# A change to a kernel

A Trainium2 kernel in raw Bass. Each change is traced through the code before it is run; then its result is given, and at the end why.

## The inputs

The reference program's inputs, by name, type and shape:

~~~text
dense_ctx: float32 [512, 16]
ids: int32 [512, 32]
tbl_0: float32 [1250, 32]
tbl_1: float32 [1250, 32]
tbl_2: float32 [1000, 32]
tbl_3: float32 [1000, 32]
tbl_4: float32 [1000, 32]
tbl_5: float32 [1000, 32]
tbl_6: float32 [12500, 32]
tbl_7: float32 [1250, 32]
tbl_8: float32 [125000, 32]
tbl_9: float32 [1000, 32]
tbl_10: float32 [1250, 32]
tbl_11: float32 [1250, 32]
tbl_12: float32 [125000, 32]
tbl_13: float32 [125000, 32]
tbl_14: float32 [1000, 32]
tbl_15: float32 [1250, 32]
tbl_16: float32 [1250, 32]
tbl_17: float32 [1250, 32]
tbl_18: float32 [1000, 32]
tbl_19: float32 [12500, 32]
tbl_20: float32 [12500, 32]
tbl_21: float32 [1000, 32]
tbl_22: float32 [1250, 32]
tbl_23: float32 [1000, 32]
tbl_24: float32 [12500, 32]
tbl_25: float32 [1250, 32]
tbl_26: float32 [1250, 32]
tbl_27: float32 [1000, 32]
tbl_28: float32 [1000, 32]
tbl_29: float32 [12500, 32]
tbl_30: float32 [125000, 32]
tbl_31: float32 [1000, 32]
W_top1: float32 [145, 512]
b_top1: float32 [512]
W_top2: float32 [512, 256]
b_top2: float32 [256]
W_top3: float32 [256, 1]
L0_rec_W0: float32 [128, 1024]
L0_rec_b0: float32 [128]
L0_rec_W1: float32 [128, 2048]
L0_rec_b1: float32 [128]
L0_rec_W2: float32 [1, 2048]
L0_rec_b2: float32 [1]
~~~

## The kernel

This version passes the check below.

~~~python
from contextlib import ExitStack
import concourse.bass as bass
from concourse import mybir
F32 = mybir.dt.float32
I32 = mybir.dt.int32
ALU = mybir.AluOpType
ACT = mybir.ActivationFunctionType
AX = mybir.AxisListType
B, F, D = 512, 32, 32
H = 64
O = 2 * H
NDENSE = 16
U1, U2 = 512, 256
P = 128
NT = B // P
DC = 8
KC = D // DC
NCH = NT * KC
C = P * DC
HC = C // 2
Q4 = C // 4
G4 = P // F
NS = F // G4
SLO = NS // 2
RING = 4
PAIRS0 = SLO // 2
PAIRS1 = 2 * NS // 2
PAIRS = PAIRS0 + PAIRS1
XQR = 4
def build(nc, tables, ids, dense_t, w0a, w0b, w0r, w1, w2, bias_cin, b2, wt1a, wt1b, bt1, wt2, bt2, wt3,
          ident_in, ones_in, mask_in, y_out):
    scratch = nc.dram_tensor("x_fields", (NCH, 2 * F, C), F32).ap()
    with ExitStack() as ctx:
        def sb(name, shape, dt=F32):
            return ctx.enter_context(nc.sbuf_tensor(name, shape, dt))
        def ps(name, shape):
            return ctx.enter_context(nc.psum_tensor(name, shape, F32))
        def sem(name):
            return ctx.enter_context(nc.semaphore(name))
        ids_sb = sb("ids_sb", [P, F], I32)
        gathered = sb("gathered", [P, F, D])
        emb = sb("emb", [P, D, G4, F])
        x4 = sb("x4", [P, 2, C])
        xs_lo = sb("xs_lo", [P, 2, SLO, C])
        xs_hi = sb("xs_hi", [P, 2, SLO, C])
        x16 = sb("x16", [F, 2, C])
        xq = sb("xq", [P, XQR, Q4])
        hid = sb("hid", [P, 2, 2, C])
        prod = sb("prod", [P, RING, 2, C])
        prod16 = sb("prod16", [2 * F, HC])
        direct = sb("direct", [P, 2, C])
        h1 = sb("h1", [P, C])
        qprod = sb("qprod", [P, Q4])
        z2 = sb("z2", [4, KC, Q4])
        dsum = sb("dsum", [P, KC, P])
        z2sum = sb("z2sum", [4, F])
        feat = sb("feat", [P, B])
        feat_small = sb("feat_small", [4 + NDENSE, B])
        hid1 = x4[:].rearrange("p s (i b) -> p (s i) b", b=B)
        hid2 = hid[:, 0, 0, :].rearrange("p (i b) -> p i b", b=B)
        y_sb = sb("y_sb", [P, NT])
        w0_sb = sb("w0_sb", [P, SLO, O])
        w0b_sb = prod[:, RING - 1, 0, 0:SLO * O].rearrange("p (t o) -> p t o", o=O)
        w0r_sb = sb("w0r_sb", [2 * F, O])
        w1_sb = sb("w1_sb", [P, NS, 2, O])
        w2_sb = sb("w2_sb", [P, F])
        bias_sb = sb("bias_sb", [P, 2])
        b2_sb = sb("b2_sb", [4, 1])
        wt1a_sb = sb("wt1a_sb", [P, U1])
        wt1b_sb = sb("wt1b_sb", [4 + NDENSE, U1])
        bt1_sb = sb("bt1_sb", [P, U1 // P])
        wt2_sb = sb("wt2_sb", [P, U1 // P, U2])
        bt2_sb = sb("bt2_sb", [P, U2 // P])
        wt3_sb = sb("wt3_sb", [P, U2 // P])
        ident = sb("ident", [P, P])
        ones = sb("ones", [P, 4])
        mask = sb("mask", [4, 4, F])
        z0_ps = ps("z0_ps", [P, 2, HC])
        z1_ps = ps("z1_ps", [P, 2, HC])
        t_ps = ps("t_ps", [P, DC // 2, P])
        q_ps = ps("q_ps", [P, 512])
        s_ps = ps("s_ps", [P, 512])
        s_w = sem("w_loaded")
        s_ids = sem("ids_loaded")
        s_gather = sem("rows_gathered")
        s_emb = sem("emb_ready")
        s_t = sem("transposed")
        s_x4 = sem("x4_ready")
        s_store = [sem(f"x_stored{i}") for i in range(2)]
        s_lo = [sem(f"lo_loaded{i}") for i in range(2)]
        s_hi = [sem(f"hi_loaded{i}") for i in range(2)]
        s_x16 = [sem(f"x16_loaded{i}") for i in range(2)]
        s_xq = [sem(f"xq_loaded{i}") for i in range(XQR)]
        s_fold = sem("w0_folded")
        s_prod = sem("prod_ready")
        s_used = sem("prod_used")
        s_p16 = sem("prod16_ready")
        s_p16u = sem("prod16_used")
        s_hid = sem("hid_ready")
        s_z0e = sem("z0_copied")
        s_z1e = sem("z1_copied")
        s_q = sem("q_ready")
        s_qp = sem("qprod_ready")
        s_s = sem("s_ready")
        s_z2 = sem("z2_ready")
        s_dsum = sem("dsum_ready")
        s_z2s = sem("z2sum_ready")
        s_feat = sem("feat_ready")
        s_m1 = sem("tower1_ready")
        s_m1e = sem("tower1_copied")
        s_m2 = sem("tower2_ready")
        s_m2e = sem("tower2_copied")
        s_y = sem("y_ready")
        s_ye = sem("y_copied")
        s_out = sem("y_stored")
        s_apart = sem("waits_apart")
        def pairs0(g, r, i):
            return i if isinstance(g, int) and KC * g + r == 0 else PAIRS * (KC * g + r - 1) + PAIRS0 + i
        def pairs1(g, r, i):
            last = isinstance(g, int) and KC * g + r == NCH - 1
            return PAIRS * (KC * g + r) + PAIRS0 + i + (0 if last else PAIRS0)
        def ring0(g, r, i):
            return (pairs0(0, r, i) if isinstance(g, int) and g == 0 else PAIRS * (r - 1) + PAIRS0 + i) % RING
        def ring1(g, r, i):
            return (pairs1(g, r, i) if isinstance(g, int) else pairs1(0, r, i)) % RING
        def wait_apart(eng, semaphore, value):
            eng.wait_ge(semaphore, value)
            eng.sem_inc(s_apart, 1)
        block = ctx.enter_context(nc.Block())
        def stages(eng, stage):
            stage(0, 0)
            stage(0, 1)
            with eng.Fori(0, NT - 1) as g:
                for r in range(2, 2 + KC):
                    stage(g, r)
            stage(NT - 1, 2)
            stage(NT - 1, 3)
        def after(g, r):
            last = isinstance(g, int) and g == NT - 1
            return not (isinstance(g, int) and g == 0 and r == 0), not (last and r == 3), not last
        @block.gpsimd
        def _(pool):
            def gather(g, first):
                pool.dma_start(ids_sb[:], ids[bass.ds(g, 1), :, :].rearrange("t p f -> (t p) f")).then_inc(s_ids, 16)
                wait_apart(pool, s_ids, 16 * (g + 1))
                if not first:
                    wait_apart(pool, s_emb, KC * g)
                for f in range(F):
                    pool.indirect_dma_start(
                        out=gathered[:, f, :], out_offset=None, in_=tables[f],
                        in_offset=bass.IndirectOffsetOnAxis(ap=ids_sb[:, f:f + 1], axis=0),
                    ).then_inc(s_gather, 16)
                wait_apart(pool, s_gather, 16 * F * (g + 1))
                if not first:
                    wait_apart(pool, s_t, 2 * KC * g)
                for k in range(KC):
                    src = gathered[:, :, DC * k:DC * k + DC].rearrange("p f d -> p d f")
                    pool.tensor_copy(emb[:, DC * k:DC * k + DC, :, :],
                                     src.unsqueeze(2).broadcast_to([P, DC, G4, F])).then_inc(s_emb, 1)
            gather(0, True)
            with pool.Fori(1, NT) as g:
                gather(g, False)
        @block.sync
        def _(sp):
            def spread(g, k):
                c = KC * g + k
                p = k % 2
                first = isinstance(g, int)
                wait_apart(sp, s_x4, 2 * (c + 1))
                sp.dma_start(scratch[bass.ds(c, 1), :, :].rearrange("a m n -> (a m) n"),
                             x4[0:2 * F, p, :]).then_inc(s_store[p], 16)
                wait_apart(sp, s_store[p], 16 * ((KC // 2) * g + k // 2 + 1))
                src = scratch[bass.ds(c, 1), :, :].rearrange("a m n -> (a m) n")
                if not first or k >= 2:
                    wait_apart(sp, s_prod, pairs1(g, k - 2, PAIRS1 // 2))
                for q in range(G4):
                    for t in range(SLO):
                        sp.dma_start(xs_lo[F * q:F * q + F, p, t, :],
                                     src[q + G4 * t:q + G4 * t + F, :]).then_inc(s_lo[p], 16)
                if not first or k >= 2:
                    wait_apart(sp, s_p16, 2 * (c - 1))
                sp.dma_start(x16[:, p, :], src[F // 2:F // 2 + F, :]).then_inc(s_x16[p], 16)
                if not first:
                    wait_apart(sp, s_qp, c - 3)
                for j in range(4):
                    sp.dma_start(xq[F * j:F * j + F, k, :],
                                 src[0:F, Q4 * j:Q4 * j + Q4]).then_inc(s_xq[k], 16)
                if not first or k >= 2:
                    wait_apart(sp, s_prod, pairs1(g, k - 2, PAIRS1))
                for q in range(G4):
                    for t in range(SLO):
                        at = q + G4 * (SLO + t)
                        sp.dma_start(xs_hi[F * q:F * q + F, p, t, :],
                                     src[at:at + F, :]).then_inc(s_hi[p], 16)
            for k in range(KC):
                spread(0, k)
            with sp.Fori(1, NT) as g:
                for k in range(KC):
                    spread(g, k)
            sp.wait_ge(s_ye, 1)
            sp.dma_start(y_out.rearrange("(p t) o -> p (t o)", t=NT), y_sb[:]).then_inc(s_out, 16)
            sp.wait_ge(s_out, 16)
        @block.scalar
        def _(act):
            loads = [(ident[:], ident_in), (w0_sb[:], w0a), (w0b_sb, w0b), (w0r_sb[:], w0r),
                     (bias_sb[:], bias_cin), (w1_sb[:], w1), (w2_sb[H:P, :], w2), (b2_sb[:], b2),
                     (ones[:], ones_in), (mask[:], mask_in), (feat_small[4:4 + NDENSE, :], dense_t),
                     (wt1a_sb[:], wt1a), (wt1b_sb[:], wt1b), (bt1_sb[:], bt1), (wt2_sb[:], wt2),
                     (bt2_sb[:], bt2), (wt3_sb[:], wt3)]
            for dst, src in loads:
                act.dma_start(dst, src).then_inc(s_w, 16)
            def copy_x(g, r, half):
                c = KC * g + r
                act.wait_ge(s_t, 2 * c + half + 1)
                if half == 0 and not (isinstance(g, int) and g == 0 and r < 2):
                    act.wait_ge(s_p16, 2 * (c - 1))
                    act.wait_ge(s_store[r % 2], 16 * ((KC // 2) * g + r // 2))
                dst = x4[:, r % 2, :].rearrange("p (b d) -> p b d", d=DC)
                nc.scalar.activation(dst[:, :, half * DC // 2:(half + 1) * DC // 2],
                                     t_ps[:].rearrange("p d b -> p b d"), ACT.Copy).then_inc(s_x4, 1)
            def copy_z0(g, r):
                c = KC * g + r
                s = r % 2
                act.wait_ge(s_p16u, c + 1)
                if not (isinstance(g, int) and g == 0 and r < 2):
                    act.wait_ge(s_prod, pairs1(g, r - 2, PAIRS1))
                z = z0_ps[:].rearrange("p h n -> p (h n)")
                def relu(out, lo, n):
                    return nc.scalar.activation(out, z[lo:lo + n, :], ACT.Relu, bias=bias_sb[lo:lo + n, 0:1])
                relu(hid[0:H, s, 0, :], 0, H)
                relu(hid[H:P, s, 0, :], 0, H)
                for q in range(G4):
                    last = relu(hid[F * q:F * q + F, s, 1, :], F * ((q + 1) % 2), F)
                last.then_inc(s_hid, 1)
                if not (isinstance(g, int) and g == 0 and r < 2):
                    act.wait_ge(s_dsum, c - 1)
                relu(direct[H:P, s, :], H, H).then_inc(s_z0e, 1)
            def copy_z1(g, r):
                c = KC * g + r
                act.wait_ge(s_used, pairs1(g, r, PAIRS1))
                z = z1_ps[:].rearrange("p h n -> p (h n)")
                nc.scalar.activation(direct[0:H, r % 2, :], z[0:H, :], ACT.Relu, bias=bias_sb[0:H, 1:2])
                if after(g, r)[0]:
                    act.wait_ge(s_q, c)
                nc.scalar.activation(h1[H:P, :], z[H:P, :], ACT.Relu, bias=bias_sb[H:P, 1:2]).then_inc(s_z1e, 1)
            def copy_z2(g, r):
                c = KC * g + r
                act.wait_ge(s_s, c + 1)
                if r % KC == 0 and not (isinstance(g, int) and g == 0 and r == 0):
                    act.wait_ge(s_z2s, g + r // KC)
                nc.scalar.activation(z2[:, r % KC, :], s_ps[0:4, 0:Q4], ACT.Relu,
                                     bias=b2_sb[:, 0:1]).then_inc(s_z2, 1)
            def stage(g, r):
                before, next1, next2 = after(g, r)
                if next2:
                    copy_x(g, r + 2, 0)
                if next1:
                    copy_z0(g, r + 1)
                if next2:
                    copy_x(g, r + 2, 1)
                if before:
                    copy_z2(g, r - 1)
                copy_z1(g, r)
            act.wait_ge(s_w, 16 * len(loads))
            for r in range(2):
                copy_x(0, r, 0)
                copy_x(0, r, 1)
            copy_z0(0, 0)
            stages(act, stage)
            copy_z2(NT - 1, KC - 1)
            for i in range(U1 // P):
                act.wait_ge(s_m1, i + 1)
                bank = (z0_ps, z1_ps)[i // 2][:, i % 2, :]
                nc.scalar.activation(hid1[:, i, :], bank, ACT.Relu, bias=bt1_sb[:, i:i + 1]).then_inc(s_m1e, 1)
            for i in range(U2 // P):
                act.wait_ge(s_m2, i + 1)
                bank = (t_ps[:].rearrange("p d b -> p (d b)"), q_ps[:])[i]
                nc.scalar.activation(hid2[:, i, :], bank, ACT.Relu, bias=bt2_sb[:, i:i + 1]).then_inc(s_m2e, 1)
            act.wait_ge(s_y, 1)
            nc.scalar.activation(y_sb[:], s_ps[:, 0:NT], ACT.Copy).then_inc(s_ye, 1)
        @block.vector
        def _(dve):
            dve.wait_ge(s_w, 16 * 17)
            for at in ((slice(F, 2 * F), slice(0, 1)), (slice(2 * F, P), slice(0, 1)), (slice(0, P), slice(1, SLO))):
                dve.tensor_tensor(w0_sb[at[0], at[1], :], w0_sb[at[0], at[1], :], w0b_sb[at[0], at[1], :],
                                  ALU.add).then_inc(s_fold, 1)
            def pair(n, to, x0, x1):
                if not isinstance(n, int) or n >= RING:
                    dve.wait_ge(s_used, n - RING + 1)
                dve.tensor_tensor(prod[:, to, :, :], x0.unsqueeze(1).broadcast_to([P, 2, C]), x1,
                                  ALU.mult).then_inc(s_prod, 1)
            def layer0(g, r):
                c = KC * g + r
                s = r % 2
                dve.wait_ge(s_x4, 2 * (c + 1))
                dve.wait_ge(s_lo[s], 16 * G4 * SLO * ((KC // 2) * g + r // 2 + 1))
                for i in range(PAIRS0):
                    pair(pairs0(g, r, i), ring0(g, r, i), x4[:, s, :], xs_lo[:, s, 2 * i:2 * i + 2, :])
                dve.wait_ge(s_x16[s], 16 * ((KC // 2) * g + r // 2 + 1))
                if not (isinstance(g, int) and g == 0 and r == 0):
                    dve.wait_ge(s_p16u, c)
                for j in range(2):
                    last = dve.tensor_tensor(prod16[F * j:F * j + F, :], x4[0:F, s, HC * j:HC * j + HC],
                                             x16[:, s, HC * j:HC * j + HC], ALU.mult)
                    last.then_inc(s_p16, 1)
            def layer1(g, r, i):
                c = KC * g + r
                s = r % 2
                t = 2 * (i // 2)
                half = ((KC // 2) * g + r // 2 + 1)
                if i == 0:
                    dve.wait_ge(s_hid, c + 1)
                if i == PAIRS1 // 2:
                    dve.wait_ge(s_hi[s], 16 * G4 * SLO * half)
                xs = xs_lo[:, s, t:t + 2, :] if t < SLO else xs_hi[:, s, t - SLO:t - SLO + 2, :]
                pair(pairs1(g, r, i), ring1(g, r, i), hid[:, s, i % 2, :], xs)
            def sum_direct(g, r):
                c = KC * g + r
                dve.wait_ge(s_z1e, c + 1)
                k = r % KC
                dve.tensor_reduce(dsum[:, k, :], direct[:, r % 2, :].rearrange("p (b d) -> p b d", d=DC),
                                  AX.X, ALU.add).then_inc(s_dsum, 1)
                if k == KC - 1:
                    dve.wait_ge(s_dsum, c + 1)
                    gb = g + r // KC
                    dve.tensor_reduce(feat[:, bass.ts(gb, P)], dsum[:].rearrange("p k b -> p b k"),
                                      AX.X, ALU.add).then_inc(s_feat, 1)
            def layer2(g, r):
                c = KC * g + r
                dve.wait_ge(s_q, c + 1)
                dve.wait_ge(s_xq[r % KC], 64 * (g + r // KC + 1))
                if not (isinstance(g, int) and g == 0 and r == 0):
                    dve.wait_ge(s_s, c)
                dve.tensor_tensor(qprod[:], q_ps[:, 0:Q4], xq[:, r % KC, :], ALU.mult).then_inc(s_qp, 1)
            def sum_z2(g, r):
                gb = g + r // KC
                dve.wait_ge(s_z2, KC * (gb + 1))
                dve.tensor_reduce(z2sum[:], z2[:].rearrange("p k (b d) -> p b k d", d=DC),
                                  AX.XY, ALU.add).then_inc(s_z2s, 1)
                dve.wait_ge(s_z2s, gb + 1)
                dve.tensor_tensor(feat_small[0:4, bass.ts(gb, P)].rearrange("p (j b) -> p j b", j=4),
                                  z2sum[:].unsqueeze(1).broadcast_to([4, 4, F]), mask[:],
                                  ALU.mult).then_inc(s_feat, 1)
            def stage(g, r):
                before, next1, _ = after(g, r)
                if next1:
                    layer0(g, r + 1)
                for i in range(PAIRS1):
                    layer1(g, r, i)
                    if i == 3 and before:
                        sum_direct(g, r - 1)
                    if i == 2 and before and (r - 2) % KC == KC - 1 and not (isinstance(g, int) and g == 0):
                        sum_z2(g, r - 2)
                    if i == 5 and before:
                        layer2(g, r - 1)
            layer0(0, 0)
            stages(dve, stage)
            sum_direct(NT - 1, KC - 1)
            layer2(NT - 1, KC - 1)
            sum_z2(NT - 1, KC - 1)
        @block.tensor
        def _(pe):
            def transposes(g, r, half):
                c = KC * g + r
                pe.wait_ge(s_emb, c + 1)
                if half or not (isinstance(g, int) and g == 0 and r == 0):
                    pe.wait_ge(s_x4, 2 * c + half)
                for i in range(DC // 2):
                    d = DC * (r % KC) + half * DC // 2 + i
                    last = pe.transpose(t_ps[:, i, :], emb[:, d, :, :].rearrange("p q f -> p (q f)"),
                                        ident[:])
                last.then_inc(s_t, 1)
            def matmuls(n, at, out, weights, start, stop):
                pe.wait_ge(s_prod, n + 1)
                for j in range(2):
                    for half in range(2):
                        last = pe.matmul(out[:, half, :], weights[j],
                                         prod[:, at, j, HC * half:HC * half + HC],
                                         start=start and j == 0, stop=stop and j == 1)
                last.then_inc(s_used, 1)
                return last
            def layer0(g, r):
                c = KC * g + r
                if not (isinstance(g, int) and g == 0 and r == 0):
                    pe.wait_ge(s_z0e, c)
                for i in range(PAIRS0):
                    matmuls(pairs0(g, r, i), ring0(g, r, i), z0_ps, [w0_sb[:, 2 * i + j, :] for j in range(2)], i == 0, False)
                pe.wait_ge(s_p16, 2 * (c + 1))
                for half in range(2):
                    rows = slice(F * half, F * half + F)
                    last = pe.matmul(z0_ps[:, half, :], w0r_sb[rows, :], prod16[rows, :],
                                     start=False, stop=True)
                last.then_inc(s_p16u, 1)
            def layer2_q(g, r):
                c = KC * g + r
                pe.wait_ge(s_z1e, c + 1)
                if not (isinstance(g, int) and g == 0 and r == 0):
                    wait_apart(pe, s_qp, c)
                for j in range(4):
                    last = pe.matmul(q_ps[F * j:F * j + F, 0:Q4], w2_sb[H:P, :], h1[H:P, Q4 * j:Q4 * j + Q4],
                                     start=True, stop=True)
                last.then_inc(s_q, 1)
            def layer2_sum(g, r):
                c = KC * g + r
                pe.wait_ge(s_qp, c + 1)
                if not (isinstance(g, int) and g == 0 and r == 0):
                    pe.wait_ge(s_z2, c)
                pe.matmul(s_ps[0:4, 0:Q4], ones[:], qprod[:], start=True, stop=True).then_inc(s_s, 1)
            def stage(g, r):
                before, next1, next2 = after(g, r)
                if next2:
                    transposes(g, r + 2, 0)
                if next1:
                    layer0(g, r + 1)
                if next2:
                    transposes(g, r + 2, 1)
                c = KC * g + r
                if before:
                    pe.wait_ge(s_z1e, c)
                for i in range(PAIRS1):
                    t = 2 * (i // 2)
                    matmuls(pairs1(g, r, i), ring1(g, r, i), z1_ps, [w1_sb[:, t + j, i % 2, :] for j in range(2)],
                                   i == 0, i == PAIRS1 - 1)
                    if i == 2 and before:
                        layer2_q(g, r - 1)
                    if i == 6 and before:
                        layer2_sum(g, r - 1)
            pe.wait_ge(s_w, 16 * 17)
            pe.wait_ge(s_fold, 3)
            for r in range(2):
                transposes(0, r, 0)
                transposes(0, r, 1)
            layer0(0, 0)
            stages(pe, stage)
            layer2_q(NT - 1, KC - 1)
            layer2_sum(NT - 1, KC - 1)
            pe.wait_ge(s_feat, 2 * NT)
            pe.wait_ge(s_z0e, NCH)
            for i in range(U1 // P):
                bank = (z0_ps, z1_ps)[i // 2][:, i % 2, :]
                pe.matmul(bank, wt1a_sb[:, P * i:P * i + P], feat[:], start=True, stop=False)
                pe.matmul(bank, wt1b_sb[:, P * i:P * i + P], feat_small[:], start=False, stop=True).then_inc(s_m1, 1)
            for i in range(U2 // P):
                bank = (t_ps[:].rearrange("p d b -> p (d b)"), q_ps[:])[i]
                for k in range(U1 // P):
                    if i == 0:
                        pe.wait_ge(s_m1e, k + 1)
                    last = pe.matmul(bank, wt2_sb[:, k, P * i:P * i + P], hid1[:, k, :],
                                     start=(k == 0), stop=(k == U1 // P - 1))
                last.then_inc(s_m2, 1)
            pe.wait_ge(s_m2e, U2 // P)
            for t in range(NT):
                for k in range(U2 // P):
                    last = pe.matmul(s_ps[:, t:t + 1], hid2[:, k, P * t:P * t + P], wt3_sb[:, k:k + 1],
                                     start=(k == 0), stop=(k == U2 // P - 1))
            last.then_inc(s_y, 1)
def kernel(**inputs):
    import numpy as np
    import concourse.bacc as bacc
    from concourse.bass_utils import run_bass_kernel_spmd
    a = {k: np.asarray(v) for k, v in inputs.items()}
    l = np.arange(F)
    q = np.arange(G4)[:, None]
    w0 = a["L0_rec_W0"].reshape(O, F, F)
    m = (l + q + G4 * np.arange(NS)[:, None, None]) % F
    mo = m[:SLO].transpose(1, 2, 0)
    ll = np.broadcast_to(l[None, :, None], mo.shape)
    w0a = w0[:, ll, mo].transpose(1, 2, 3, 0).reshape(P, SLO, O)
    w0b = w0[:, mo, ll].transpose(1, 2, 3, 0).reshape(P, SLO, O)
    w0r = w0[:, l, (l + F // 2) % F].T
    w1 = a["L0_rec_W1"].reshape(O, H, F)
    order = np.r_[H:O, 0:H]
    mm = np.broadcast_to(m.transpose(1, 2, 0)[..., None], (G4, F, NS, 2))
    hh = F * ((q[:, :, None, None] + np.arange(2)) % 2) + l[None, :, None, None]
    w1t = w1[order][:, np.broadcast_to(hh, mm.shape), mm].transpose(1, 2, 3, 4, 0).reshape(P, NS, 2, O)
    wt1 = a["W_top1"]
    arrays = {
        "ids": a["ids"].reshape(P, NT, F).transpose(1, 0, 2),
        "dense_t": a["dense_ctx"].reshape(P, NT, NDENSE).transpose(2, 1, 0).reshape(NDENSE, B),
        "w0a": w0a, "w0b": w0b, "w0r": np.concatenate([w0r, w0r]), "w1": w1t,
        "w2": a["L0_rec_W2"].reshape(H, F),
        "bias_cin": np.stack([a["L0_rec_b0"], a["L0_rec_b1"][order]], axis=1),
        "b2": np.repeat(a["L0_rec_b2"].reshape(1, 1), 4, axis=0),
        "wt1a": wt1[order], "wt1b": np.concatenate([np.repeat(wt1[O:O + 1], 4, axis=0), wt1[O + 1:]]),
        "bt1": a["b_top1"].reshape(U1 // P, P).T,
        "wt2": a["W_top2"].reshape(U1 // P, P, U2).transpose(1, 0, 2),
        "bt2": a["b_top2"].reshape(U2 // P, P).T, "wt3": a["W_top3"].reshape(U2 // P, P).T,
        "ident": np.eye(P, dtype=np.float32),
        "ones": np.repeat(np.eye(4, dtype=np.float32), F, axis=0),
        "mask": np.repeat(np.eye(4, dtype=np.float32), F, axis=1).reshape(4, 4, F),
    }
    arrays = {k: np.ascontiguousarray(v) for k, v in arrays.items()}
    tables = {f"tbl_{f}": a[f"tbl_{f}"] for f in range(F)}
    nc = bacc.Bacc("TRN2", target_bir_lowering=False, num_devices=1)
    def dram(name, x):
        return nc.dram_tensor(f"in_{name}", x.shape, mybir.dt.from_np(x.dtype), kind="ExternalInput").ap()
    tabs = [dram(k, v) for k, v in tables.items()]
    args = [dram(k, v) for k, v in arrays.items()]
    y = nc.dram_tensor("out_y", (B, 1), F32, kind="ExternalOutput").ap()
    build(nc, tabs, *args, y)
    feeds = {f"in_{k}": v for k, v in {**tables, **arrays}.items()}
    r = run_bass_kernel_spmd(nc, [feeds], core_ids=[0])
    return r.results[0]["out_y"]
~~~

## The check

Each version is built for the chip and then run in the instruction-level simulator with its race detector on. The run must end, and the outputs must be finite and agree with the reference within bounds. A version can fail by a data race, a semaphore race, a deadlock, NaN or inf, wrong values, a read of memory that it has not written, or a refusal by the build. The simulator fills memory that was never written with NaN and refuses most reads of bytes that still belong to an earlier tile.

## Change 1, to the kernel above

~~~diff
--- before.py
+++ after.py
@@ -2,6 +2,7 @@
 import concourse.bass as bass
 from concourse import mybir
 F32 = mybir.dt.float32
+F32R = mybir.dt.float32r
 I32 = mybir.dt.int32
 ALU = mybir.AluOpType
 ACT = mybir.ActivationFunctionType
@@ -22,9 +23,10 @@
 G4 = P // F
 NS = F // G4
 SLO = NS // 2
-RING = 4
+RING = 2
+SRING = 2
 PAIRS0 = SLO // 2
-PAIRS1 = 2 * NS // 2
+PAIRS1 = NS // 2
 PAIRS = PAIRS0 + PAIRS1
 XQR = 4
 def build(nc, tables, ids, dense_t, w0a, w0b, w0r, w1, w2, bias_cin, b2, wt1a, wt1b, bt1, wt2, bt2, wt3,
@@ -39,14 +41,17 @@
             return ctx.enter_context(nc.semaphore(name))
         ids_sb = sb("ids_sb", [P, F], I32)
         gathered = sb("gathered", [P, F, D])
-        emb = sb("emb", [P, D, G4, F])
+        emb = sb("emb", [P, 2, DC, G4, F])
         x4 = sb("x4", [P, 2, C])
         xs_lo = sb("xs_lo", [P, 2, SLO, C])
-        xs_hi = sb("xs_hi", [P, 2, SLO, C])
+        xs_hi = sb("xs_hi", [P, SLO, C])
         x16 = sb("x16", [F, 2, C])
         xq = sb("xq", [P, XQR, Q4])
         hid = sb("hid", [P, 2, 2, C])
         prod = sb("prod", [P, RING, 2, C])
+        raw = sb("raw", [P, 2, C])
+        part_hi = sb("part_hi", [P, SRING, 2, C], F32R)
+        part_lo = sb("part_lo", [P, SRING, 2, C], F32R)
         prod16 = sb("prod16", [2 * F, HC])
         direct = sb("direct", [P, 2, C])
         h1 = sb("h1", [P, C])
@@ -60,9 +65,12 @@
         hid2 = hid[:, 0, 0, :].rearrange("p (i b) -> p i b", b=B)
         y_sb = sb("y_sb", [P, NT])
         w0_sb = sb("w0_sb", [P, SLO, O])
-        w0b_sb = prod[:, RING - 1, 0, 0:SLO * O].rearrange("p (t o) -> p t o", o=O)
+        w0b_sb = raw[:, 0, 0:SLO * O].rearrange("p (t o) -> p t o", o=O)
         w0r_sb = sb("w0r_sb", [2 * F, O])
-        w1_sb = sb("w1_sb", [P, NS, 2, O])
+        w1_sb = sb("w1_sb", [P, NS, O])
+        w1_hi = sb("w1_hi", [P, NS, O], F32R)
+        w1_lo = sb("w1_lo", [P, NS, O], F32R)
+        w1b_sb = hid[:, 0, 0, :].rearrange("p (t o) -> p t o", o=O)
         w2_sb = sb("w2_sb", [P, F])
         bias_sb = sb("bias_sb", [P, 2])
         b2_sb = sb("b2_sb", [4, 1])
@@ -88,12 +96,16 @@
         s_x4 = sem("x4_ready")
         s_store = [sem(f"x_stored{i}") for i in range(2)]
         s_lo = [sem(f"lo_loaded{i}") for i in range(2)]
-        s_hi = [sem(f"hi_loaded{i}") for i in range(2)]
+        s_hi = sem("hi_loaded")
         s_x16 = [sem(f"x16_loaded{i}") for i in range(2)]
         s_xq = [sem(f"xq_loaded{i}") for i in range(XQR)]
         s_fold = sem("w0_folded")
         s_prod = sem("prod_ready")
         s_used = sem("prod_used")
+        s_raw = sem("raw_ready")
+        s_part_hi = sem("part_hi_ready")
+        s_part_lo = sem("part_lo_ready")
+        s_parts_used = sem("parts_used")
         s_p16 = sem("prod16_ready")
         s_p16u = sem("prod16_used")
         s_hid = sem("hid_ready")
@@ -151,59 +163,63 @@
                         in_offset=bass.IndirectOffsetOnAxis(ap=ids_sb[:, f:f + 1], axis=0),
                     ).then_inc(s_gather, 16)
                 wait_apart(pool, s_gather, 16 * F * (g + 1))
-                if not first:
-                    wait_apart(pool, s_t, 2 * KC * g)
                 for k in range(KC):
+                    if not first or k >= 2:
+                        wait_apart(pool, s_t, 2 * (KC * g + k - 1))
                     src = gathered[:, :, DC * k:DC * k + DC].rearrange("p f d -> p d f")
-                    pool.tensor_copy(emb[:, DC * k:DC * k + DC, :, :],
+                    pool.tensor_copy(emb[:, k % 2, :, :, :],
                                      src.unsqueeze(2).broadcast_to([P, DC, G4, F])).then_inc(s_emb, 1)
             gather(0, True)
             with pool.Fori(1, NT) as g:
                 gather(g, False)
         @block.sync
         def _(sp):
+            def shifted(c, at, tiles):
+                row = scratch[bass.ds(c, 1), at:at + 1, 0:1]
+                return bass.AP(row.tensor, row.offset, [[C, F], [G4 * C, tiles], [1, C]],
+                               runtime_checks=row.runtime_checks)
             def spread(g, k):
                 c = KC * g + k
                 p = k % 2
                 first = isinstance(g, int)
                 wait_apart(sp, s_x4, 2 * (c + 1))
-                sp.dma_start(scratch[bass.ds(c, 1), :, :].rearrange("a m n -> (a m) n"),
-                             x4[0:2 * F, p, :]).then_inc(s_store[p], 16)
+                rows = scratch[bass.ds(c, 1), :, :].rearrange("a m n -> (a m) n")
+                sp.dma_start(rows, x4[0:2 * F, p, :]).then_inc(s_store[p], 16)
                 wait_apart(sp, s_store[p], 16 * ((KC // 2) * g + k // 2 + 1))
-                src = scratch[bass.ds(c, 1), :, :].rearrange("a m n -> (a m) n")
                 if not first or k >= 2:
                     wait_apart(sp, s_prod, pairs1(g, k - 2, PAIRS1 // 2))
                 for q in range(G4):
-                    for t in range(SLO):
-                        sp.dma_start(xs_lo[F * q:F * q + F, p, t, :],
-                                     src[q + G4 * t:q + G4 * t + F, :]).then_inc(s_lo[p], 16)
+                    sp.dma_start(xs_lo[F * q:F * q + F, p, :, :], shifted(c, q, SLO)).then_inc(s_lo[p], 16)
                 if not first or k >= 2:
                     wait_apart(sp, s_p16, 2 * (c - 1))
-                sp.dma_start(x16[:, p, :], src[F // 2:F // 2 + F, :]).then_inc(s_x16[p], 16)
+                sp.dma_start(x16[:, p, :], rows[F // 2:F // 2 + F, :]).then_inc(s_x16[p], 16)
+                if first and k == 0:
+                    spread_hi(0, 0)
                 if not first:
                     wait_apart(sp, s_qp, c - 3)
                 for j in range(4):
-                    sp.dma_start(xq[F * j:F * j + F, k, :],
-                                 src[0:F, Q4 * j:Q4 * j + Q4]).then_inc(s_xq[k], 16)
+                    sp.dma_start(xq[F * j:F * j + F, k, :], rows[0:F, Q4 * j:Q4 * j + Q4]).then_inc(s_xq[k], 16)
                 if not first or k >= 2:
-                    wait_apart(sp, s_prod, pairs1(g, k - 2, PAIRS1))
+                    spread_hi(g, k - 1)
+            def spread_hi(g, r):
+                c = KC * g + r
+                if not isinstance(g, int) or c > 0:
+                    wait_apart(sp, s_prod, pairs1(g, r - 1, PAIRS1))
                 for q in range(G4):
-                    for t in range(SLO):
-                        at = q + G4 * (SLO + t)
-                        sp.dma_start(xs_hi[F * q:F * q + F, p, t, :],
-                                     src[at:at + F, :]).then_inc(s_hi[p], 16)
+                    sp.dma_start(xs_hi[F * q:F * q + F, :, :], shifted(c, G4 * SLO + q, SLO)).then_inc(s_hi, 16)
             for k in range(KC):
                 spread(0, k)
             with sp.Fori(1, NT) as g:
                 for k in range(KC):
                     spread(g, k)
+            spread_hi(NT - 1, KC - 1)
             sp.wait_ge(s_ye, 1)
             sp.dma_start(y_out.rearrange("(p t) o -> p (t o)", t=NT), y_sb[:]).then_inc(s_out, 16)
             sp.wait_ge(s_out, 16)
         @block.scalar
         def _(act):
             loads = [(ident[:], ident_in), (w0_sb[:], w0a), (w0b_sb, w0b), (w0r_sb[:], w0r),
-                     (bias_sb[:], bias_cin), (w1_sb[:], w1), (w2_sb[H:P, :], w2), (b2_sb[:], b2),
+                     (bias_sb[:], bias_cin), (w1_sb[:], w1[:, 0, :, :]), (w1b_sb, w1[:, 1, :, :]), (w2_sb[H:P, :], w2), (b2_sb[:], b2),
                      (ones[:], ones_in), (mask[:], mask_in), (feat_small[4:4 + NDENSE, :], dense_t),
                      (wt1a_sb[:], wt1a), (wt1b_sb[:], wt1b), (bt1_sb[:], bt1), (wt2_sb[:], wt2),
                      (bt2_sb[:], bt2), (wt3_sb[:], wt3)]
@@ -218,7 +234,13 @@
                 dst = x4[:, r % 2, :].rearrange("p (b d) -> p b d", d=DC)
                 nc.scalar.activation(dst[:, :, half * DC // 2:(half + 1) * DC // 2],
                                      t_ps[:].rearrange("p d b -> p b d"), ACT.Copy).then_inc(s_x4, 1)
-            def copy_z0(g, r):
+            def round_part(g, r, i):
+                n = PAIRS1 * (KC * g + r) + i
+                act.wait_ge(s_raw, n + 1)
+                if not isinstance(n, int) or n >= SRING:
+                    act.wait_ge(s_parts_used, n - SRING + 1)
+                nc.scalar.activation(part_hi[:, i % SRING, :, :], raw[:], ACT.Copy).then_inc(s_part_hi, 1)
+            def copy_z0(g, r, rounds):
                 c = KC * g + r
                 s = r % 2
                 act.wait_ge(s_p16u, c + 1)
@@ -229,6 +251,8 @@
                     return nc.scalar.activation(out, z[lo:lo + n, :], ACT.Relu, bias=bias_sb[lo:lo + n, 0:1])
                 relu(hid[0:H, s, 0, :], 0, H)
                 relu(hid[H:P, s, 0, :], 0, H)
+                if rounds:
+                    round_part(g, r - 1, 1)
                 for q in range(G4):
                     last = relu(hid[F * q:F * q + F, s, 1, :], F * ((q + 1) % 2), F)
                 last.then_inc(s_hid, 1)
@@ -237,7 +261,7 @@
                 relu(direct[H:P, s, :], H, H).then_inc(s_z0e, 1)
             def copy_z1(g, r):
                 c = KC * g + r
-                act.wait_ge(s_used, pairs1(g, r, PAIRS1))
+                act.wait_ge(s_parts_used, PAIRS1 * (c + 1))
                 z = z1_ps[:].rearrange("p h n -> p (h n)")
                 nc.scalar.activation(direct[0:H, r % 2, :], z[0:H, :], ACT.Relu, bias=bias_sb[0:H, 1:2])
                 if after(g, r)[0]:
@@ -252,12 +276,17 @@
                                      bias=b2_sb[:, 0:1]).then_inc(s_z2, 1)
             def stage(g, r):
                 before, next1, next2 = after(g, r)
+                round_part(g, r, 0)
                 if next2:
                     copy_x(g, r + 2, 0)
                 if next1:
-                    copy_z0(g, r + 1)
+                    copy_z0(g, r + 1, True)
+                else:
+                    round_part(g, r, 1)
                 if next2:
                     copy_x(g, r + 2, 1)
+                for i in range(2, PAIRS1):
+                    round_part(g, r, i)
                 if before:
                     copy_z2(g, r - 1)
                 copy_z1(g, r)
@@ -265,7 +294,7 @@
             for r in range(2):
                 copy_x(0, r, 0)
                 copy_x(0, r, 1)
-            copy_z0(0, 0)
+            copy_z0(0, 0, False)
             stages(act, stage)
             copy_z2(NT - 1, KC - 1)
             for i in range(U1 // P):
@@ -280,10 +309,13 @@
             nc.scalar.activation(y_sb[:], s_ps[:, 0:NT], ACT.Copy).then_inc(s_ye, 1)
         @block.vector
         def _(dve):
-            dve.wait_ge(s_w, 16 * 17)
+            dve.wait_ge(s_w, 16 * 18)
             for at in ((slice(F, 2 * F), slice(0, 1)), (slice(2 * F, P), slice(0, 1)), (slice(0, P), slice(1, SLO))):
                 dve.tensor_tensor(w0_sb[at[0], at[1], :], w0_sb[at[0], at[1], :], w0b_sb[at[0], at[1], :],
                                   ALU.add).then_inc(s_fold, 1)
+            dve.tensor_copy(w1_hi[:], w1b_sb).then_inc(s_fold, 1)
+            dve.wait_ge(s_fold, 4)
+            dve.tensor_tensor(w1_lo[:], w1b_sb, w1_hi[:], ALU.subtract).then_inc(s_fold, 1)
             def pair(n, to, x0, x1):
                 if not isinstance(n, int) or n >= RING:
                     dve.wait_ge(s_used, n - RING + 1)
@@ -293,7 +325,7 @@
                 c = KC * g + r
                 s = r % 2
                 dve.wait_ge(s_x4, 2 * (c + 1))
-                dve.wait_ge(s_lo[s], 16 * G4 * SLO * ((KC // 2) * g + r // 2 + 1))
+                dve.wait_ge(s_lo[s], 16 * G4 * ((KC // 2) * g + r // 2 + 1))
                 for i in range(PAIRS0):
                     pair(pairs0(g, r, i), ring0(g, r, i), x4[:, s, :], xs_lo[:, s, 2 * i:2 * i + 2, :])
                 dve.wait_ge(s_x16[s], 16 * ((KC // 2) * g + r // 2 + 1))
@@ -303,17 +335,28 @@
                     last = dve.tensor_tensor(prod16[F * j:F * j + F, :], x4[0:F, s, HC * j:HC * j + HC],
                                              x16[:, s, HC * j:HC * j + HC], ALU.mult)
                     last.then_inc(s_p16, 1)
-            def layer1(g, r, i):
+            def layer1(g, r, i, between=None):
                 c = KC * g + r
                 s = r % 2
-                t = 2 * (i // 2)
-                half = ((KC // 2) * g + r // 2 + 1)
+                n = PAIRS1 * c + i
                 if i == 0:
                     dve.wait_ge(s_hid, c + 1)
                 if i == PAIRS1 // 2:
-                    dve.wait_ge(s_hi[s], 16 * G4 * SLO * half)
-                xs = xs_lo[:, s, t:t + 2, :] if t < SLO else xs_hi[:, s, t - SLO:t - SLO + 2, :]
-                pair(pairs1(g, r, i), ring1(g, r, i), hid[:, s, i % 2, :], xs)
+                    dve.wait_ge(s_hi, 16 * G4 * (c + 1))
+                t = 2 * i
+                xs = xs_lo[:, s, t:t + 2, :] if t < SLO else xs_hi[:, t - SLO:t - SLO + 2, :]
+                if not isinstance(n, int) or n > 0:
+                    dve.wait_ge(s_part_lo, n)
+                dve.tensor_tensor(raw[:], hid[:, s, 1, :].unsqueeze(1).broadcast_to([P, 2, C]), xs,
+                                  ALU.mult).then_inc(s_raw, 1)
+                pair(pairs1(g, r, i), ring1(g, r, i), hid[:, s, 0, :], xs)
+                if between:
+                    between(g, r - 1)
+                dve.wait_ge(s_part_hi, n + 1)
+                if not isinstance(n, int) or n >= SRING:
+                    dve.wait_ge(s_parts_used, n - SRING + 1)
+                dve.tensor_tensor(part_lo[:, i % SRING, :, :], raw[:], part_hi[:, i % SRING, :, :],
+                                  ALU.subtract).then_inc(s_part_lo, 1)
             def sum_direct(g, r):
                 c = KC * g + r
                 dve.wait_ge(s_z1e, c + 1)
@@ -346,13 +389,9 @@
                 if next1:
                     layer0(g, r + 1)
                 for i in range(PAIRS1):
-                    layer1(g, r, i)
-                    if i == 3 and before:
-                        sum_direct(g, r - 1)
-                    if i == 2 and before and (r - 2) % KC == KC - 1 and not (isinstance(g, int) and g == 0):
+                    layer1(g, r, i, {1: sum_direct, 2: layer2}.get(i) if before else None)
+                    if i == 1 and (r - 2) % KC == KC - 1 and not (isinstance(g, int) and g == 0):
                         sum_z2(g, r - 2)
-                    if i == 5 and before:
-                        layer2(g, r - 1)
             layer0(0, 0)
             stages(dve, stage)
             sum_direct(NT - 1, KC - 1)
@@ -366,8 +405,7 @@
                 if half or not (isinstance(g, int) and g == 0 and r == 0):
                     pe.wait_ge(s_x4, 2 * c + half)
                 for i in range(DC // 2):
-                    d = DC * (r % KC) + half * DC // 2 + i
-                    last = pe.transpose(t_ps[:, i, :], emb[:, d, :, :].rearrange("p q f -> p (q f)"),
+                    last = pe.transpose(t_ps[:, i, :], emb[:, r % 2, half * DC // 2 + i, :, :].rearrange("p q f -> p (q f)"),
                                         ident[:])
                 last.then_inc(s_t, 1)
             def matmuls(n, at, out, weights, start, stop):
@@ -379,6 +417,15 @@
                                          start=start and j == 0, stop=stop and j == 1)
                 last.then_inc(s_used, 1)
                 return last
+            def matmuls_parts(g, r, i):
+                pe.wait_ge(s_part_lo, PAIRS1 * (KC * g + r) + i + 1)
+                for j in range(2):
+                    for w, p in ((w1_hi, part_hi), (w1_hi, part_lo), (w1_lo, part_hi)):
+                        for half in range(2):
+                            last = pe.matmul(z1_ps[:, half, :], w[:, 2 * i + j, :],
+                                             p[:, i % SRING, j, HC * half:HC * half + HC], start=False,
+                                             stop=i == PAIRS1 - 1 and j == 1 and w is w1_lo)
+                last.then_inc(s_parts_used, 1)
             def layer0(g, r):
                 c = KC * g + r
                 if not (isinstance(g, int) and g == 0 and r == 0):
@@ -418,15 +465,15 @@
                 if before:
                     pe.wait_ge(s_z1e, c)
                 for i in range(PAIRS1):
-                    t = 2 * (i // 2)
-                    matmuls(pairs1(g, r, i), ring1(g, r, i), z1_ps, [w1_sb[:, t + j, i % 2, :] for j in range(2)],
-                                   i == 0, i == PAIRS1 - 1)
-                    if i == 2 and before:
+                    matmuls(pairs1(g, r, i), ring1(g, r, i), z1_ps, [w1_sb[:, 2 * i + j, :] for j in range(2)],
+                            i == 0, False)
+                    if i == 1 and before:
                         layer2_q(g, r - 1)
-                    if i == 6 and before:
+                    if i == 3 and before:
                         layer2_sum(g, r - 1)
-            pe.wait_ge(s_w, 16 * 17)
-            pe.wait_ge(s_fold, 3)
+                    matmuls_parts(g, r, i)
+            pe.wait_ge(s_w, 16 * 18)
+            pe.wait_ge(s_fold, 5)
             for r in range(2):
                 transposes(0, r, 0)
                 transposes(0, r, 1)
@@ -472,7 +519,7 @@
     order = np.r_[H:O, 0:H]
     mm = np.broadcast_to(m.transpose(1, 2, 0)[..., None], (G4, F, NS, 2))
     hh = F * ((q[:, :, None, None] + np.arange(2)) % 2) + l[None, :, None, None]
-    w1t = w1[order][:, np.broadcast_to(hh, mm.shape), mm].transpose(1, 2, 3, 4, 0).reshape(P, NS, 2, O)
+    w1t = w1[order][:, np.broadcast_to(hh, mm.shape), mm].transpose(1, 2, 4, 3, 0).reshape(P, 2, NS, O)
     wt1 = a["W_top1"]
     arrays = {
         "ids": a["ids"].reshape(P, NT, F).transpose(1, 0, 2),
~~~

### Trace

1. The diff, hunk by hunk.
 - Constants: `RING = 2`, `SRING = 2`, `PAIRS1 = NS // 2` = 4. With NS=8 and SLO=4, PAIRS0=2 and PAIRS=6.
 - Buffers: `emb` becomes two slots of one chunk and `xs_hi` a single slot. `raw`, `part_hi`, `part_lo`, `w1_hi` and `w1_lo` are new, the last four in F32R. `w0b_sb` moves into `raw`, and `w1b_sb` aliases `hid[:, 0, 0, :]`.
 - Semaphores: `s_hi` is single; `s_raw`, `s_part_hi`, `s_part_lo`, `s_parts_used` are new.
 - Pool: the `s_t` wait is per chunk. SP: `shifted` merges SLO loads, and `spread_hi` is split off and delayed.
 - Scalar: `round_part`, another load, and `copy_z1` waits on `s_parts_used`.
 - Vector: w1 is split; `layer1` makes raw, prod and part_lo; `sum_direct`, `layer2`, `sum_z2` move.
 - Tensor: `matmuls_parts`; `layer2_q` after i=1, `layer2_sum` after i=3. Host: w1 transposed to [P, 2, NS, O].

2. Space. Does the growth fit?
 Removed per partition: emb 8192, xs_hi 16384, prod 16384, w1_sb 4096, in all 45056. Added: raw 8192, the parts 32768, w1_hi and w1_lo 8192, in all 49152. Net growth is 4096.
 The old declarations add to about 201676 bytes, so the new total is about 205772. The Trainium skill's SBUF page gives about 208 KiB usable, 212992 bytes. About 7 KiB remains.

3. Pair numbering with PAIRS=6.
 Vector order is layer0(0) 0,1; layer0(1) 2,3; layer1(0) 4..7; layer0(2) 8,9; layer1(1) 10..13. The formulas give pairs0(1)=2, pairs1(0)=4, pairs0(2)=8, pairs1(1)=10. For c=15, `last` drops PAIRS0: 90+2=92, after layer1(14) at 88..91.
 Every base is even, so both ring indices equal i%2 and successive pairs alternate slots. `s_used >= n-1` names the reader of pair n-2.

4. Startup aliases. Can `hid` or `raw` be overwritten while the folds still read them?
 There are now 18 loads, and `16 * 18` matches. w0b takes 512 floats of raw's 2048; w1b takes 8*128=1024, exactly C.
 The first hid write, `copy_z0(0, 0, False)`, waits `s_p16u >= 1`. PE gives that after layer0(0), which follows `pe.wait_ge(s_fold, 5)`; the fifth increment is on the last reader of w1b. The first raw write waits on `s_hid`, which is later still. `dve.wait_ge(s_fold, 4)` orders w1_hi before its subtract.

5. The emb ring. Chunk c writes slot k%2 after `s_t >= 2*(c-1)`, meaning both transpose halves of chunk c-2 are done.
 c=2 waits 2; c=4 (g=1,k=0) waits 6; c=15 waits 28. PE reads slot r%2, the same parity because KC is even. Gathering batch g still waits `s_emb >= 4g`.

6. The merged loads. Does `shifted` address the old rows?
 Dims are F rows of step C, `tiles` of step 4C, then C elements, giving row at+f+4t. The largest is 16+3+31+12=62, below 64. The destination is [32, 4, 1024], with partitions in dim 0 only. A dynamic c lies in `row.offset`, copied with `row.runtime_checks`; how the builder treats these is not printed.
 `s_lo` gains 4*16=64 per chunk, matching `16 * G4 * (...)`.

7. xs_lo and xs_hi reuse. The raw product does not increment `s_prod`; does the SP wait cover its read?
 Within `layer1` the raw multiply precedes `pair(...)` on the Vector queue, which the Trainium skill's PSUM page calls strict FIFO. The instructions flow through one pipeline in order, so the later pair's increment follows the raw read.
 For lo, `pairs1(c-2, 2)` covers i=0,1, exactly t=0..3. For hi, `spread_hi(c)` waits all four pairs of c-1.
 Calls: hi(0) in spread(0,0), hi(1) in spread(0,2), hi(3) in spread(1,0) as r=-1, hi(14) in spread(3,3), hi(15) after the loop with wait 84+8=92. Each chunk loads once.
 `s_hi >= 64*(c+1)` cannot be filled by a later chunk: hi(c+1) waits for pairs that come after that wait.

8. raw and the parts. With n=4c+i, raw n waits `s_part_lo >= n`. That subtract itself waited `s_part_hi >= n`, so the Scalar read of raw n-1 is also finished.
 `round_part` and the subtract wait `s_parts_used >= n-1`, PE's release of n-2. PE waited for `s_part_lo` of n-2, so the Vector read of that part_hi slot is covered. At n=0 and n=1 there is no wait and the slots are fresh. Slot i%2 equals n%2.

9. Deadlock, middle stage c. Scalar begins with round(c,0) and needs raw(c,0). Vector first runs layer0(c+1), needing x4(c+1) from Scalar stage c-1 and lo(c+1). PE runs transposes(c+2,0) and layer0(c+1), with `s_z0e >= c+1` met in stage c-1.
 transposes(c+2,1) needs copy_x(c+2,0), directly after round(c,0). Vector's part_lo(0) follows; raw(1) and pair(1) feed round(c,1), which comes before Scalar's `s_dsum` wait. `sum_direct` at i=1 needs `s_z1e >= c` from stage c-1.
 raw(2) needs hi(c), at the end of spread(c+1), after layer1(c-1); x4(c+1) is already there. No edge leads back.

10. Deadlock, second half. PE after matmuls(1) does layer2_q(c-1), then parts(1). Vector layer2(c-1) sits between pair(2) and part_lo(2) and needs `s_q >= c`, which layer2_q gives without part_lo(2).
 layer2_sum follows matmuls(3), and pair(3) comes after layer2. Scalar's copy_z2(c-1) follows round(c,3), which needs only parts(1).
 sum_z2 at r=5, i=1 needs `s_z2 >= 4(g+1)`, met in the previous stage. Scalar then waits for it after rounds 2 and 3. No cycle. In the last stage, the `else` branch still makes round 1, so each n is rounded once.

11. hid and direct. copy_z0(c+1) waits all pairs of c-1; raw(c-1,3) precedes the last pair. Splitting the relus with round_part leaves `s_hid` after all of them. direct's top half waits `s_dsum >= c`, the sum of c-1.

12. PSUM accumulation. matmuls i=0 starts both z1 banks at j=0; every parts matmul has `start=False` on the same full 128 rows. copy_z1 waits `s_parts_used >= 4(c+1)`, incremented on the last matmul of the chunk, and PE completes matmuls in order. The next chunk's start waits `s_z1e`.

13. Values and legality. The host's (1,2,4,3,0) puts the hid half second, so plane 0 pairs with hid 0 and plane 1 with raw; weight index 2i+j matches tile t+j. hi·hi+hi·lo+lo·hi loses only lo·lo, which is tiny. Both F32R operands are written as F32R by Vector or Scalar, and each matmul stays inside one 512-column bank. The Trainium skill does not list further float32r operand rules.

14. Weighing. No race, cycle or miscount remains. The riskiest access is the single-slot xs_hi write, closed by `wait_apart(sp, s_prod, pairs1(g, r - 1, PAIRS1))`. Residual doubt lies in the hand-built dynamic AP and the float32r build rules. The forecast is that the version passes.

Verdict before the run: it passes the check (chance of passing: 80 in 100).

### Result

The version passed the check.

## Why change 1 passed

A near version deadlocked:

~~~text
DeadlockException: Deadlock detected!
simulate(): machine quiescent with 52 timeline(s) still parked — deadlock:
  core 0 I-1190: parked on SemWait { wait: SyncWait { sync_type: semaphore, id: 108, ant_name: Some("lo_loaded0"), wait_mode: sem_ge_imm, wait_value: Some(256), wait_reg: None }, receive_overhead_ns: 7 }
  core 0 I-1739: parked on SemWait { wait: SyncWait { sync_type: semaphore, id: 118, ant_name: Some("prod_ready"), wait_mode: sem_ge_imm, wait_value: Some(1), wait_reg: None }, receive_overhead_ns: 29 }
[cut]
~~~

From that version to this one:

~~~diff
--- before.py
+++ after.py
@@ -326,5 +326,5 @@
                 s = r % 2
                 dve.wait_ge(s_x4, 2 * (c + 1))
-                dve.wait_ge(s_lo[s], 16 * G4 * SLO * ((KC // 2) * g + r // 2 + 1))
+                dve.wait_ge(s_lo[s], 16 * G4 * ((KC // 2) * g + r // 2 + 1))
                 for i in range(PAIRS0):
                     pair(pairs0(g, r, i), ring0(g, r, i), x4[:, s, :], xs_lo[:, s, 2 * i:2 * i + 2, :])
@@ -346,4 +346,6 @@
                 t = 2 * i
                 xs = xs_lo[:, s, t:t + 2, :] if t < SLO else xs_hi[:, t - SLO:t - SLO + 2, :]
+                if not isinstance(n, int) or n > 0:
+                    dve.wait_ge(s_part_lo, n)
                 dve.tensor_tensor(raw[:], hid[:, s, 1, :].unsqueeze(1).broadcast_to([P, 2, C]), xs,
                                   ALU.mult).then_inc(s_raw, 1)
~~~

The riskiest place is a threshold that has to shrink along with the number of DMAs. Each `spread` once issued `G4 * SLO` = 16 loads per chunk into `xs_lo`. `shifted` merges the SLO loads of each q, so 4 remain, each adding 16, which makes 64 per chunk. `dve.wait_ge(s_lo[s], 16 * G4 * ((KC // 2) * g + r // 2 + 1))` asks for exactly 64 at chunk 0.

The near version kept the factor SLO and asked for 256. Its message shows that wait: `lo_loaded0` at 256. Slot 0's next loads belong to chunk 2, and they sit behind `wait_apart(sp, s_prod, pairs1(g, k - 2, PAIRS1 // 2))`. That needs products Vector makes only after its own wait, so the count stops at 64. The other printed wait, `prod_ready` at 1, fits the first `matmuls`, starved by Vector. In the earlier kernel 16 loads matched 256.

The rule is from the code: a `wait_ge` threshold must not exceed the increments that can be issued before it is met. The added `dve.wait_ge(s_part_lo, n)` has no part in this deadlock. It orders the rewrite of `raw` after the subtract that reads it; the printed run does not show what happens without it.

On a chip. No chip run of this version is shown, and a pass in the simulator leaves that open.

The trace in hindsight. Step 6 decided it: "`s_lo` gains 4*16=64 per chunk, matching"; the near run is that count gone wrong. Steps 4, 5 and 7 to 12 cover the other reuse and order.

Step 10 is false in "which needs only parts(1)": `round_part` also waits `s_raw` at n+1, and raw(3) waits for part_lo(2). That still closes no cycle, because layer2_q comes before parts(1).

Step 9 is false in "raw(1) and pair(1) feed round(c,1)": of the two only raw(1) feeds it, through `s_raw`, and pair(1) is issued after raw(1).

Step 7's increment order leans on an inference from queue FIFO. Steps 6 and 13 left the dynamic AP and the float32r build rules open; the pass settles both for the builder and simulator.

To carry over. When several DMAs that increment one semaphore are merged into fewer, recount the increments per trip against every wait on it, and check whether later increments sit behind work that the wait itself holds back.
